# A change to a kernel

A Trainium2 kernel in Tile. Each change is traced through the code before it is run; then its result is given, and at the end why.

## The inputs

From the reference program:

~~~python
kernel_name = 'mk_cond_resid_d2_seqx_r2_4a87ed'
_drawn_inputs = setup_inputs
def setup_inputs(seed: int=0):
    np.random.seed(seed)
    _w = jnp.asarray
    def _rec_inputs():
        import jax
        import jax.numpy as jnp
        _rk = jax.random.key(seed)
        x = -0.000125 + 0.9999 * jax.random.normal(jax.random.fold_in(_rk, 1), (4, 1024, 512), jnp.float32)
        _lenS = 1024 - jax.random.randint(jax.random.fold_in(_rk, 7), (4,), 0, max(1, 1024 // 4) + 1, jnp.int32)
        _lenS2 = 1024 - jax.random.randint(jax.random.fold_in(_rk, 8), (4,), 0, max(1, 1024 // 4) + 1, jnp.int32)
        cond_1024 = 0.00513981 + 1.0024 * jax.random.normal(jax.random.fold_in(_rk, 11), (4, 512), jnp.float32)
        return (x, cond_1024)
    x, cond_1024 = _rec_inputs()
    def _L0_cond_setup():
        import jax, jax.numpy as jnp
        import numpy as np
        IN_FEATURES = 512
        OUT_FEATURES = 512
        BATCH = 32
        SEQ = 512
        EPS = 1e-08
        key = jax.random.key(seed)
        k1, k2, k3 = jax.random.split(key, 3)
        Efou = jax.random.normal(k1, (BATCH, SEQ, IN_FEATURES), dtype=jnp.float32)
        y = jax.random.normal(k2, (BATCH, IN_FEATURES), dtype=jnp.float32)
        weight = jax.random.normal(k3, (IN_FEATURES, OUT_FEATURES), dtype=jnp.float32)
        return {'Efou': Efou, 'y': y, 'weight': weight}
    _L0_cond_all = _L0_cond_setup()
    _L0_cond_in = {k: v for k, v in _L0_cond_all.items() if k in ('weight',)}
    del _L0_cond_all
    def _L1_cond_setup():
        import jax, jax.numpy as jnp
        import numpy as np
        D, HS, HE, E, K = (512, 1024, 512, 8, 2)
        B, T = (4, 512)
        N_SHARED = 1
        key = jax.random.key(seed)
        ks = jax.random.split(key, 9)
        g = lambda k, shape, s: jax.random.normal(k, shape, jnp.float32) * s
        return {'x': g(ks[0], (B, T, D), 1.0), 't_emb': g(ks[1], (B, D), 1.0), 'router_W': g(ks[2], (2 * D, E), 0.01), 'router_bias': jnp.zeros((E,), jnp.float32), 'w1': g(ks[3], (D, HS), 0.02), 'w3': g(ks[4], (D, HS), 0.02), 'w2': g(ks[5], (HS, D), 0.02), 'W1e': g(ks[6], (E, D, HE), 0.02), 'W2e': g(ks[7], (E, HE, D), 0.02)}
    _L1_cond_all = _L1_cond_setup()
    _L1_cond_in = {k: v for k, v in _L1_cond_all.items() if k in ('router_W', 'router_bias', 'w1', 'w3', 'w2', 'W1e', 'W2e')}
    del _L1_cond_all
    return {'x': x, 'cond_1024': cond_1024, 'L0_cond_weight': _L0_cond_in['weight'], 'L1_cond_router_W': _L1_cond_in['router_W'], 'L1_cond_router_bias': _L1_cond_in['router_bias'], 'L1_cond_w1': _L1_cond_in['w1'], 'L1_cond_w3': _L1_cond_in['w3'], 'L1_cond_w2': _L1_cond_in['w2'], 'L1_cond_W1e': _L1_cond_in['W1e'], 'L1_cond_W2e': _L1_cond_in['W2e']}
def setup_inputs(seed=0):
    import zlib
    import numpy as np
    out = dict(_drawn_inputs(seed))
    spreads = {'L1_cond_router_bias': (0.0, 0.769)}
    factors = {'L1_cond_router_W': 19.985}
    for name, (base, spread) in spreads.items():
        noise = np.random.default_rng([zlib.crc32(name.encode()), seed]).standard_normal(out[name].shape)
        drawn = base * np.exp(spread * noise) if base else spread * noise
        out[name] = jnp.asarray(drawn.astype(out[name].dtype))
    for name, factor in factors.items():
        out[name] = (out[name] * factor).astype(out[name].dtype)
    return out
~~~

## The kernel

This version passes the check below. Lines that stand in the diff are not repeated here, as marked.

~~~python
import math
from contextlib import ExitStack
import concourse.bass as bass
import concourse.tile as tile
# ... lines 5 to 20 stand in the diff
    tc: tile.TileContext,
    x: bass.AP,
    cond: bass.AP,
    w0: bass.AP,
    router_w: bass.AP,
    router_bias: bass.AP,
    w1: bass.AP,
    w3: bass.AP,
    w2: bass.AP,
    w1e: bass.AP,
    w2e: bass.AP,
    out: bass.AP,
):
    nc = tc.nc
# ... lines 35 to 188 stand in the diff
            t_logit[:, b : b + 1, :].to_broadcast([P, NS, E]),
# ... lines 190 to 290 stand in the diff
    "L0_cond_weight",
    "L1_cond_router_W",
    "L1_cond_router_bias",
    "L1_cond_w1",
    "L1_cond_w3",
    "L1_cond_w2",
    "L1_cond_W1e",
    "L1_cond_W2e",
]
_OUTS = [((4, 1024, 512), "float32")]
def kernel(**inputs):
    import numpy as _np
    import concourse.bacc as _bacc
    import concourse.tile as _tile
    from concourse import mybir as _mybir
    from concourse.bass_utils import run_bass_kernel_spmd as _run
    nc = _bacc.Bacc("TRN2", target_bir_lowering=False, num_devices=1)
    arrays, args = {}, []
    for name in _INS:
        a = _np.ascontiguousarray(inputs[name])
        arrays[f"in_{name}_dram"] = a
        args.append(nc.dram_tensor(f"in_{name}_dram", a.shape, _mybir.dt.from_np(a.dtype), kind="ExternalInput").ap())
    for i, (shape, dtype) in enumerate(_OUTS):
        dt = _mybir.dt.from_np(_np.dtype(dtype))
        args.append(nc.dram_tensor(f"out_{i}_dram", shape, dt, kind="ExternalOutput").ap())
    with _tile.TileContext(nc) as tc:
        kernel_body(tc, *args)
    r = _run(nc, [arrays], core_ids=[0])
    got = tuple(r.results[0][f"out_{i}_dram"] for i in range(len(_OUTS)))
    return got[0]
~~~

## The check

Each version is built for the chip and then run in the instruction-level simulator with its race detector on. The run must end, and the outputs must be finite and agree with the reference within bounds. A version can fail by a data race, a semaphore race, a deadlock, NaN or inf, wrong values, a read of memory that it has not written, or a refusal by the build. The simulator fills memory that was never written with NaN and refuses most reads of bytes that still belong to an earlier tile. Tile gives a tile its slot at its first write; tiles of one tag take their slots in the order in which the code first writes them, while other ready work may be reordered; a deadlock over slots is found when the kernel is built. The race detector takes semaphore waits and drains, with what follows from them, as order. Queue order serves between TensorE's matmuls and transposes, except in the row-tile case below; on another engine it does not order a compute instruction's write after an earlier compute instruction's read, whatever the distance. It also counts as data races, when nothing orders them, two engines on one PSUM bank and 32-partition quadrant, reads included; two matmuls from different row tiles of one tiling mode into one bank and quadrant; and two Pool instructions in which different Q7 cores both read or both write the same 16 partitions, the cores being counted from each operand's start partition. A wait on an engine's compute instruction covers its earlier compute instructions. Most reads of SBUF or PSUM bytes last written under another tensor's name are refused, padding included.

## Change 1, to the kernel above

~~~diff
--- before.py
+++ after.py
@@ -5,16 +5,20 @@
 from concourse import mybir
 from concourse._compat import with_exitstack
 from concourse.bass import ds, ts
-from concourse.masks import make_identity
 FP = mybir.dt.float32
+I32 = mybir.dt.int32
+U32 = mybir.dt.uint32
 AF = mybir.ActivationFunctionType
 ALU = mybir.AluOpType
 AX = mybir.AxisListType
 P = 128
+Q = 32
 TB = 512
+GS = 256
 EPS = 1e-8
 DENOM_MIN = 1e-9
 LOWEST = -3.0e38
+TAIL = 2
 @with_exitstack
 def kernel_body(
     ctx: ExitStack,
@@ -35,154 +39,196 @@
     B, S, D = x.shape
     HS = w1.shape[1]
     E, _, HE = w1e.shape
+    N = B * S
     KC = D // P
-    NB = B * S // TB
+    NB = N // TB
     NS = TB // P
+    NT = N // P
     BPB = S // TB
-    NHALF = HS // HE
+    HSC = HS // P
     HC = HE // P
+    SUB = GS // P
+    SEGS = GS // Q
+    NSLOT = 2 * N // GS + E - 1
+    ROWS = NSLOT * GS
+    LINES = ROWS // Q
     scale = 1.0 / math.sqrt(D)
     third = 1.0 / 3.0
-    x_r = x.rearrange("b (c s p) d -> (b c) p s d", s=NS, p=P)
-    out_r = out.rearrange("b (c s p) d -> (b c) p s d", s=NS, p=P)
+    early = NB - TAIL
+    x_f = x.rearrange("b s d -> (b s) d")
+    out_f = out.rearrange("b s d -> (b s) d")
+    ctx.enter_context(tc.manual_schedule())
     const = ctx.enter_context(tc.tile_pool(name="const", bufs=1))
-    resid = ctx.enter_context(tc.tile_pool(name="resid", bufs=1))
-    wpool = ctx.enter_context(tc.tile_pool(name="wpool", bufs=2))
-    hpool = ctx.enter_context(tc.tile_pool(name="hpool", bufs=2))
-    tmp = ctx.enter_context(tc.tile_pool(name="tmp", bufs=2))
+    big = ctx.enter_context(tc.tile_pool(name="big", bufs=early))
+    keep = ctx.enter_context(tc.tile_pool(name="keep", bufs=TAIL))
+    shw = ctx.enter_context(tc.tile_pool(name="shw", bufs=1))
+    dram = ctx.enter_context(tc.tile_pool(name="dram", bufs=1, space=bass.MemoryType.DRAM))
     ps_a = ctx.enter_context(tc.tile_pool(name="ps_a", bufs=4, space=bass.MemoryType.PSUM))
     ps_b = ctx.enter_context(tc.tile_pool(name="ps_b", bufs=4, space=bass.MemoryType.PSUM))
     def bank_a(name):
         return ps_a.tile([P, TB], FP, tag="a", name=name)
     def bank_b(name):
         return ps_b.tile([P, TB], FP, tag="b", name=name)
-    cond_sb = const.tile([B, D], FP, name="cond_sb")
-    nc.sync.dma_start(out=cond_sb, in_=cond)
-    w0_sb = wpool.tile([P, KC, D], FP, tag="w3", name="w0_sb")
-    nc.sync.dma_start(out=w0_sb, in_=w0.rearrange("(k p) o -> p k o", p=P))
-    rw_sb = const.tile([P, 2 * KC, E], FP, name="rw_sb")
-    nc.sync.dma_start(out=rw_sb, in_=router_w.rearrange("(k p) e -> p k e", p=P))
+    x1_d = dram.tile([N, D], FP, name="x1_d")
+    ys_d = dram.tile([ROWS, D], FP, name="ys_d")
+    base_d = dram.tile([early * TB, D], FP, name="base_d")
+    tok_d = dram.tile([ROWS, 1], I32, name="tok_d")
+    x1_segs = x1_d.rearrange("n (g c) -> (n g) c", c=P)
+    def rows_to_features(eng, tile_ap, dram_2d):
+        v = dram_2d.rearrange("(g k j) o -> g j k o", g=KC, k=KC, j=Q)
+        for g in range(KC):
+            eng.dma_start(out=tile_ap[ts(g, Q)], in_=v[g])
+    def load_segments(eng, tile_ap, dram_rows):
+        v = dram_rows.rearrange("(q i) (g c) -> g i q c", i=Q, c=P)
+        for g in range(KC):
+            eng.dma_start(out=tile_ap[ts(g, Q)], in_=v[g])
+    def store_segments(eng, dram_rows, tile_ap):
+        v = dram_rows.rearrange("(q i) (g c) -> g i q c", i=Q, c=P)
+        for g in range(KC):
+            eng.dma_start(out=v[g], in_=tile_ap[ts(g, Q)])
+    idx = [const.tile([P, NT], I32, name=f"idx{i}") for i in range(2)]
+    gate = [const.tile([P, NT], FP, name=f"gate{i}") for i in range(2)]
+    owner = const.tile([1, NSLOT], I32, name="owner")
+    toks = const.tile([P, LINES], I32, name="toks")
+    rw_sb = const.tile([P, 2, KC, E], FP, name="rw_sb")
     bias_sb = const.tile([P, E], FP, name="bias_sb")
-    nc.sync.dma_start(out=bias_sb, in_=router_bias.partition_broadcast(P))
-    acc, xT = [], []
-    for blk in range(NB):
-        a = resid.tile([P, NS, D], FP, tag=f"acc{blk}", name=f"acc{blk}")
-        nc.gpsimd.dma_start(out=a, in_=x_r[blk])
-        acc.append(a)
-        xT.append(resid.tile([P, KC, TB], FP, tag=f"xT{blk}", name=f"xT{blk}"))
-    def load_unit(u):
-        wa = wpool.tile([P, KC, HE], FP, tag="wa", name=f"wa{u}")
-        wb = wpool.tile([P, HC, D], FP, tag="wb", name=f"wb{u}")
-        wg = None
-        if u < NHALF:
-            wg = wpool.tile([P, KC, HE], FP, tag="w3", name=f"wg{u}")
-            cols = ts(u, HE)
-            first, second = w1[:, cols], w2[cols, :]
-            nc.sync.dma_start(out=wg, in_=w3[:, cols].rearrange("(k p) h -> p k h", p=P))
-        else:
-            first, second = w1e[u - NHALF], w2e[u - NHALF]
-        nc.sync.dma_start(out=wa, in_=first.rearrange("(k p) h -> p k h", p=P))
-        nc.sync.dma_start(out=wb, in_=second.rearrange("(k p) d -> p k d", p=P))
-        return wa, wg, wb
-    ident = const.tile([P, P], FP, name="ident")
-    make_identity(nc, ident)
-    falling = const.tile([P, NB * NS, E], FP, name="falling")
-    for e in range(E):
-        nc.gpsimd.memset(falling[:, :, e : e + 1], float(E - e))
-    condT = const.tile([P, KC, B], FP, name="condT")
-    ysT = const.tile([P, KC, B], FP, name="ysT")
-    ys2 = const.tile([P, KC, B], FP, name="ys2")
+    score = const.tile([P, NT, E], FP, name="score")
+    dmod = const.tile([P, KC * B], FP, name="dmod")
+    t_logit = const.tile([P, B, E], FP, name="t_logit")
+    w1_sb = shw.tile([P, KC, HS], FP, name="w1_sb")
+    w3_sb = shw.tile([P, KC, HS], FP, name="w3_sb")
+    w2_sb = shw.tile([P, HSC, D], FP, name="w2_sb")
+    lin_ctx = ctx.enter_context(ExitStack())
+    lin0 = lin_ctx.enter_context(tc.tile_pool(name="lin0", bufs=1))
+    lseg = lin_ctx.enter_context(tc.tile_pool(name="lseg", bufs=3))
+    lin = lin_ctx.enter_context(tc.tile_pool(name="lin", bufs=2))
+    cond_sb = lin0.tile([B, D], FP, name="cond_sb")
+    cond_p = lin0.tile([B, KC, P], FP, name="cond_p")
+    ident4 = lin0.tile([B, B], FP, name="ident4")
+    w0_sb = lin0.tile([P, KC, D], FP, name="w0_sb")
+    condT = lin0.tile([P, KC, B], FP, name="condT")
+    ysT = lin0.tile([P, KC, B], FP, name="ysT")
+    ys2 = lin0.tile([P, KC, B], FP, name="ys2")
+    var = lin0.tile([P, KC * B], FP, name="var")
+    newt = lin0.tile([P, KC * B], FP, name="newt")
+    prod = lin0.tile([P, KC, B, E], FP, name="prod")
+    segs, xTs, x1T = {}, {}, {}
+    def load_x(eng, blk):
+        segs[blk] = lseg.tile([P, TB // Q, P], FP, tag="seg", name=f"seg{blk}")
+        load_segments(eng, segs[blk], x_f[ts(blk, TB)])
+    nc.gpsimd.dma_start(out=cond_sb, in_=cond)
+    rows_to_features(nc.sync, w0_sb, w0)
+    load_x(nc.scalar, 0)
+    nc.gpsimd.memset(ident4, 0.0)
+    nc.gpsimd.affine_select(
+        out=ident4, in_=ident4, compare_op=ALU.not_equal, fill=1.0, base=0, pattern=[[-1, B]], channel_multiplier=1
+    )
+    ones = const.tile([P, 2 * P], FP, name="ones")
+    nc.gpsimd.memset(ones, 1.0)
+    for r in range(2):
+        rows_to_features(nc.gpsimd, rw_sb[:, r], router_w[ts(r, D)])
+    nc.gpsimd.dma_start(out=bias_sb, in_=router_bias.partition_broadcast(P))
+    load_x(nc.sync, 1)
+    nc.vector.tensor_copy(
+        cond_p.rearrange("b k (g j) -> b g k j", g=KC), cond_sb.rearrange("b (g k j) -> b g k j", g=KC, k=KC)
+    )
     pc = bank_b("pc")
     for k in range(KC):
-        nc.tensor.transpose(pc[:, ds(k * B, B)], cond_sb[:, ts(k, P)], ident[:B, :B])
+        nc.tensor.transpose(pc[:, ds(k * B, B)], cond_p[:, k], ident4)
     nc.vector.tensor_copy(condT, pc[:, : KC * B].rearrange("p (k b) -> p k b", b=B))
     nc.vector.tensor_scalar(ysT, condT, scale, None, ALU.mult)
     nc.vector.tensor_tensor(ys2, ysT, ysT, ALU.mult)
-    w0sq = hpool.tile([P, KC, D], FP, tag="h", name="w0sq")
-    nc.vector.tensor_tensor(w0sq, w0_sb, w0_sb, ALU.mult)
-    pd = bank_b("pd")
-    for oc in range(KC):
+    before = const.tile([P, P], FP, name="before")
+    nc.gpsimd.memset(before, 0.0)
+    nc.gpsimd.affine_select(
+        out=before, in_=before, compare_op=ALU.is_ge, fill=1.0, base=0, pattern=[[-1, P]], channel_multiplier=1
+    )
+    falling = const.tile([P, NT, E], FP, name="falling")
+    for e in range(E):
+        nc.gpsimd.memset(falling[:, :, e : e + 1], float(E - e))
+    steps = const.tile([P, NSLOT], FP, name="steps")
+    nc.gpsimd.iota(steps, pattern=[[1, NSLOT]], base=0, channel_multiplier=0, allow_small_or_imprecise_dtypes=True)
+    token = const.tile([P, NT], I32, name="token")
+    nc.gpsimd.iota(token, pattern=[[P, NT]], base=0, channel_multiplier=1)
+    part = const.tile([P, 1], FP, name="part")
+    for g in range(KC):
+        nc.gpsimd.memset(part[ts(g, Q)], float(g))
+    nc.gpsimd.memset(toks, 0)
+    nc.gpsimd.dma_start(out=tok_d.rearrange("(p c) o -> p (c o)", p=P), in_=toks[:, : ROWS // P])
+    def by_chunk(ap):
+        return ap.rearrange("p (g k j) -> p k g j", g=KC, k=KC)
+    def new_wm(b):
+        return lin.tile([P, KC, KC, P], FP, tag="wm", name=f"wm{b}")
+    def modulate(wm, b, k):
+        nc.vector.tensor_scalar(
+            wm[:, k].rearrange("p k (g j) -> p k g j", g=KC),
+            by_chunk(w0_sb[:, k, :]),
+            ysT[:, k, b : b + 1],
+            None,
+            ALU.mult,
+        )
+    def new_xT(blk):
+        xTs[blk] = lin.tile([P, KC, TB], FP, tag="xT", name=f"xT{blk}")
+    def turn_x(blk, k):
+        nc.vector.transpose(xTs[blk][:, k, :], segs[blk][:, :, ts(k, Q)])
+    w0sq = keep.tile([P, KC, KC, P], FP, tag="keep", name="w0sq")
+    wms = {0: new_wm(0)}
+    new_xT(0)
+    for k in range(KC):
+        modulate(wms[0], 0, k)
+        turn_x(0, k)
+        nc.scalar.activation(
+            w0sq[:, k].rearrange("p k (g j) -> p k g j", g=KC), by_chunk(w0_sb[:, k, :]), AF.Square
+        )
+    for k in range(KC):
+        nc.vector.tensor_tensor(
+            prod[:, k],
+            condT[:, k, :].unsqueeze(2).to_broadcast([P, B, E]),
+            rw_sb[:, 1, k, :].unsqueeze(1).to_broadcast([P, B, E]),
+            ALU.mult,
+        )
+    def norm():
+        pd = bank_b("pd")
+        for oc in range(KC):
+            for k in range(KC):
+                nc.tensor.matmul(
+                    pd[:, ds(oc * B, B)], lhsT=w0sq[:, k, oc, :], rhs=ys2[:, k, :], start=(k == 0), stop=(k == KC - 1)
+                )
+        pt = bank_b("pt")
         for k in range(KC):
             nc.tensor.matmul(
-                pd[:, ds(oc * B, B)],
-                lhsT=w0sq[:, k, ts(oc, P)],
-                rhs=ys2[:, k, :],
+                pt[:, : B * E],
+                lhsT=ones[:, :P],
+                rhs=prod[:, k].rearrange("p b e -> p (b e)"),
                 start=(k == 0),
                 stop=(k == KC - 1),
             )
-    var = const.tile([P, KC * B], FP, name="var")
-    dmod = const.tile([P, KC * B], FP, name="dmod")
-    newt = const.tile([P, KC * B], FP, name="newt")
-    nc.vector.tensor_scalar(var, pd[:, : KC * B], EPS, None, ALU.add)
-    nc.scalar.activation(newt, var, AF.Sqrt)
-    nc.vector.reciprocal(dmod, newt)
-    nc.vector.tensor_tensor(newt, dmod, dmod, ALU.mult)
-    nc.vector.tensor_tensor(newt, newt, var, ALU.mult)
-    nc.vector.tensor_scalar(newt, newt, -0.5, 1.5, ALU.mult, ALU.add)
-    nc.vector.tensor_tensor(dmod, dmod, newt, ALU.mult)
-    condB = hpool.tile([P, KC, B, P], FP, tag="h", name="condB")
-    for k in range(KC):
-        nc.vector.tensor_copy(condB[:, k], condT[:, k, :].unsqueeze(2).to_broadcast([P, B, P]))
-    pt = bank_b("pt")
-    for b in range(B):
-        for k in range(KC):
-            nc.tensor.matmul(
-                pt[:, ds(b * E, E)],
-                lhsT=condB[:, k, b, :],
-                rhs=rw_sb[:, KC + k, :],
-                start=(k == 0),
-                stop=(k == KC - 1),
-            )
-    t_logit = const.tile([P, B, E], FP, name="t_logit")
-    nc.vector.tensor_copy(t_logit, pt[:, : B * E].rearrange("p (b e) -> p b e", e=E))
-    score = const.tile([P, NB * NS, E], FP, name="score")
-    def modulated(b):
-        wm = hpool.tile([P, KC, D], FP, tag="h", name=f"wm{b}")
-        for k in range(KC):
-            nc.vector.tensor_scalar(wm[:, k, :], w0_sb[:, k, :], ysT[:, k, b : b + 1], None, ALU.mult)
-        return wm
-    def x_transpose(blk):
-        for k in range(KC):
-            pb = bank_b(f"pxt{blk}_{k}")
-            for s in range(NS):
-                nc.tensor.transpose(pb[:, ts(s, P)], acc[blk][:, s, ts(k, P)], ident)
-            nc.scalar.copy(xT[blk][:, k, :], pb)
-    def linear(blk, wm):
+        nc.vector.tensor_scalar(var, pd[:, : KC * B], EPS, None, ALU.add)
+        nc.scalar.activation(newt, var, AF.Sqrt)
+        nc.vector.reciprocal(dmod, newt)
+        nc.vector.tensor_tensor(newt, dmod, dmod, ALU.mult)
+        nc.vector.tensor_tensor(newt, newt, var, ALU.mult)
+        nc.vector.tensor_scalar(newt, newt, -0.5, 1.5, ALU.mult, ALU.add)
+        nc.vector.tensor_tensor(dmod, dmod, newt, ALU.mult)
+        nc.vector.tensor_copy(t_logit, pt[:, : B * E].rearrange("p (b e) -> p b e", e=E))
+    def residual(blk, oc, pa):
         b = blk // BPB
-        pas = []
-        for oc in range(KC):
-            pa = bank_a(f"pl{blk}_{oc}")
-            for k in range(KC):
-                nc.tensor.matmul(
-                    pa,
-                    lhsT=wm[:, k, ts(oc, P)],
-                    rhs=xT[blk][:, k, :],
-                    start=(k == 0),
-                    stop=(k == KC - 1),
-                )
-            pas.append(pa)
-        for oc in range(KC):
-            nc.vector.scalar_tensor_tensor(
-                xT[blk][:, oc, :],
-                pas[oc],
-                dmod[:, ds(oc * B + b, 1)],
-                xT[blk][:, oc, :],
-                ALU.mult,
-                ALU.add,
-            )
-    def route_and_turn(blk):
+        nc.vector.scalar_tensor_tensor(
+            x1T[blk][:, oc, :], pa, dmod[:, ds(oc * B + b, 1)], xTs[blk][:, oc, :], ALU.mult, ALU.add
+        )
+    def route(blk):
         b = blk // BPB
         pr = bank_b(f"pr{blk}")
         for s in range(NS):
             for k in range(KC):
                 nc.tensor.matmul(
                     pr[:, ds(s * E, E)],
-                    lhsT=xT[blk][:, k, ts(s, P)],
-                    rhs=rw_sb[:, k, :],
+                    lhsT=x1T[blk][:, k, ts(s, P)],
+                    rhs=rw_sb[:, 0, k, :],
                     start=(k == 0),
                     stop=(k == KC - 1),
                 )
-        logit = tmp.tile([P, NS, E], FP, tag="logit", name=f"logit{blk}")
+        logit = lin.tile([P, NS, E], FP, tag="logit", name=f"logit{blk}")
         nc.vector.tensor_tensor(
             logit,
             pr[:, : NS * E].rearrange("p (s e) -> p s e", e=E),
@@ -190,101 +236,363 @@
             ALU.add,
         )
         nc.scalar.activation(score[:, ts(blk, NS), :], logit, AF.Sigmoid)
-        for s in range(NS):
-            pb = bank_b(f"px1{blk}_{s}")
+    def turn_back(blk):
+        back = lin.tile([P, TB // Q, P], FP, tag="back", name=f"back{blk}")
+        for k in range(KC):
+            nc.vector.transpose(back[:, :, ts(k, Q)], x1T[blk][:, k, :])
+        store_segments(nc.sync, x1_d[ts(blk, TB)], back)
+    for blk in range(NB):
+        b = blk // BPB
+        if blk >= early:
+            x1T[blk] = keep.tile([P, KC, TB], FP, tag="keep", name=f"x1T{blk}")
+        else:
+            x1T[blk] = big.tile([P, KC, TB], FP, tag="big", name=f"x1T{blk}")
+        pas = [bank_a(f"pl{blk}_{oc}") for oc in range(KC)]
+        def product(oc, k):
+            nc.tensor.matmul(
+                pas[oc], lhsT=wms[b][:, k, oc, :], rhs=xTs[blk][:, k, :], start=(k == 0), stop=(k == KC - 1)
+            )
+        if blk == 0:
             for k in range(KC):
-                nc.tensor.transpose(pb[:, ts(k, P)], xT[blk][:, k, ts(s, P)], ident)
-            nc.scalar.copy(acc[blk][:, s, :], pb)
-    units = [load_unit(0)]
-    wm = modulated(0)
-    x_transpose(0)
-    for blk in range(NB):
-        linear(blk, wm)
+                for oc in range(KC):
+                    product(oc, k)
+            norm()
         if blk + 1 < NB:
-            x_transpose(blk + 1)
-            if (blk + 1) % BPB == 0:
-                wm = modulated((blk + 1) // BPB)
-        route_and_turn(blk)
-    NT = NB * NS
-    sel = const.tile([P, NT, E], FP, name="sel")
-    hit = const.tile([P, NT, E], FP, name="hit")
-    one = const.tile([P, NT, E], FP, name="one")
-    two = const.tile([P, NT, E], FP, name="two")
-    gate = const.tile([P, NT, E], FP, name="gate")
-    top = const.tile([P, NT], FP, name="top")
-    den = const.tile([P, NT], FP, name="den")
-    live = const.tile([P, NT], FP, name="live")
+            new_xT(blk + 1)
+        if (blk + 1) % BPB == 0 and blk + 1 < NB:
+            wms[b + 1] = new_wm(b + 1)
+        for oc in range(KC):
+            if blk > 0:
+                for k in range(KC):
+                    product(oc, k)
+            if blk + 1 < NB:
+                turn_x(blk + 1, oc)
+                if (blk + 1) % BPB == 0:
+                    modulate(wms[b + 1], b + 1, oc)
+            residual(blk, oc, pas[oc])
+        if blk + 2 < NB:
+            load_x(nc.sync, blk + 2)
+        if blk > 0:
+            route(blk - 1)
+            turn_back(blk - 1)
+        if blk == 1:
+            rows_to_features(nc.sync, w1_sb, w1)
+        if blk == 2:
+            rows_to_features(nc.sync, w3_sb, w3)
+        if blk == 3:
+            nc.sync.dma_start(out=w2_sb, in_=w2.rearrange("(k p) d -> p k d", p=P))
     def wide(v):
         return v.unsqueeze(2).to_broadcast([P, NT, E])
+    later = {}
+    rt_ctx = ctx.enter_context(ExitStack())
+    def row_tile(name):
+        return later["row"].tile([P, D], FP, tag="row", name=name)
+    def open_pools():
+        lin_ctx.close()
+        for name, bufs in (("hpool", 3), ("tmp", 2), ("row", 18)):
+            later[name] = ctx.enter_context(tc.tile_pool(name=name, bufs=bufs))
+        rt = rt_ctx.enter_context(tc.tile_pool(name="rt", bufs=1))
+        for name in ("sel", "hit", "one", "two"):
+            later[name] = rt.tile([P, NT, E], FP, name=name)
+        for name in ("picked", "run"):
+            later[name] = rt.tile([P, E, NT], FP, name=name)
+        for name in ("top", "den", "live", "half"):
+            later[name] = rt.tile([P, NT], FP, name=name)
+        for name in ("cnt", "shift", "ns", "upto"):
+            later[name] = rt.tile([P, E], FP, name=name)
+        later["last"] = rt.tile([P, E + 1], FP, name="last")
+        later["full"] = rt.tile([P, E, N // GS], FP, name="full")
+        later["edge"] = rt.tile([P, N // GS], FP, name="edge")
+        later["own"] = rt.tile([P, NSLOT, E], FP, name="own")
+        later["ownf"] = rt.tile([P, NSLOT], FP, name="ownf")
+        later["high"] = rt.tile([P, NT], I32, name="high")
+        later["low"] = rt.tile([P, NT], I32, name="low")
+        later["addr"] = [rt.tile([P, NT], I32, name=f"addr{i}") for i in range(2)]
+        later["toks_raw"] = rt.tile([P, LINES], I32, name="toks_raw")
     def pick(onehot):
+        sel, hit, top = later["sel"], later["hit"], later["top"]
         nc.vector.tensor_reduce(top, sel, AX.X, ALU.max)
         nc.vector.tensor_tensor(hit, sel, wide(top), ALU.is_equal)
         nc.vector.tensor_tensor(hit, hit, falling, ALU.mult)
         nc.vector.tensor_reduce(top, hit, AX.X, ALU.max)
         nc.vector.tensor_tensor(onehot, falling, wide(top), ALU.is_equal)
-    def gates():
-        nc.vector.tensor_tensor(
-            sel, score, bias_sb.unsqueeze(1).to_broadcast([P, NT, E]), ALU.add
-        )
-        pick(one)
+    def pick_first():
+        nc.vector.tensor_tensor(later["sel"], score, bias_sb.unsqueeze(1).to_broadcast([P, NT, E]), ALU.add)
+        pick(later["one"])
+    def pick_second():
+        one, two, sel = later["one"], later["two"], later["sel"]
         nc.vector.scalar_tensor_tensor(sel, one, LOWEST, sel, ALU.mult, ALU.add)
         pick(two)
-        nc.vector.tensor_tensor(one, one, two, ALU.add)
-        nc.vector.tensor_tensor(two, one, score, ALU.mult)
-        nc.vector.tensor_reduce(den, two, AX.X, ALU.add)
+    def count():
+        one, two, picked, run, last, cnt = (later[n] for n in ("one", "two", "picked", "run", "last", "cnt"))
+        nc.vector.tensor_tensor(picked.rearrange("p e t -> p t e"), one, two, ALU.add)
+        nc.vector.tensor_tensor_scan(
+            run.rearrange("p e t -> p (e t)"), ones, picked.rearrange("p e t -> p (e t)"), 0.0, ALU.mult, ALU.add
+        )
+        nc.vector.memset(last[:, 0:1], 0.0)
+        nc.vector.tensor_copy(last[:, 1:].unsqueeze(2), run[:, :, NT - 1 : NT])
+        nc.vector.tensor_tensor(cnt, last[:, 1:], last[:, :E], ALU.subtract)
+    def across():
+        pp = bank_a("pp")
+        later["pp"] = pp
+        nc.tensor.matmul(pp[:, :E], lhsT=before, rhs=later["cnt"], start=True, stop=True)
+        nc.tensor.matmul(pp[:, ds(E, E)], lhsT=ones[:, :P], rhs=later["cnt"], start=True, stop=True)
+    def slots_of_experts():
+        pp, cnt, shift, last, edge, full, ns, upto, own, ownf = (
+            later[n] for n in ("pp", "cnt", "shift", "last", "edge", "full", "ns", "upto", "own", "ownf")
+        )
+        nc.vector.tensor_tensor(shift, pp[:, :E], last[:, :E], ALU.subtract)
+        nc.vector.tensor_copy(cnt, pp[:, ds(E, E)])
+        nc.vector.tensor_scalar(edge, steps[:, : N // GS], float(GS), None, ALU.mult)
+        nc.vector.tensor_tensor(
+            full,
+            cnt.unsqueeze(2).to_broadcast([P, E, N // GS]),
+            edge.unsqueeze(1).to_broadcast([P, E, N // GS]),
+            ALU.is_gt,
+        )
+        nc.vector.tensor_reduce(ns, full, AX.X, ALU.add)
+        nc.vector.tensor_tensor_scan(upto, ones[:, :E], ns, 0.0, ALU.mult, ALU.add)
+        nc.vector.tensor_tensor(
+            own,
+            steps.unsqueeze(2).to_broadcast([P, NSLOT, E]),
+            upto.unsqueeze(1).to_broadcast([P, NSLOT, E]),
+            ALU.is_ge,
+        )
+        nc.vector.tensor_reduce(ownf, own, AX.X, ALU.add)
+        nc.vector.tensor_scalar(owner, ownf[0:1, :], float(E - 1), None, ALU.min)
+    def positions():
+        run, picked, shift, upto, ns, hit, top = (
+            later[n] for n in ("run", "picked", "shift", "upto", "ns", "hit", "top")
+        )
+        nc.vector.tensor_tensor(upto, upto, ns, ALU.subtract)
+        nc.vector.scalar_tensor_tensor(shift, upto, float(GS), shift, ALU.mult, ALU.add)
+        nc.vector.tensor_tensor(run, run, picked, ALU.subtract)
+        nc.vector.tensor_tensor(run, run, shift.unsqueeze(2).to_broadcast([P, E, NT]), ALU.add)
+        for onehot, i in ((later["one"], 0), (later["two"], 1)):
+            nc.vector.tensor_tensor(hit, onehot, run.rearrange("p e t -> p t e"), ALU.mult)
+            nc.vector.tensor_reduce(top, hit, AX.X, ALU.add)
+            nc.vector.tensor_copy(idx[i], top)
+    def addresses():
+        high, low = later["high"], later["low"]
+        for i in range(2):
+            nc.vector.tensor_scalar(high, idx[i], 5, None, ALU.arith_shift_right)
+            nc.vector.tensor_scalar(low, idx[i], Q - 1, None, ALU.bitwise_and)
+            nc.vector.scalar_tensor_tensor(later["addr"][i], low, float(LINES), high, ALU.mult, ALU.add)
+    def gates():
+        hit, den, live, top, half = (later[n] for n in ("hit", "den", "live", "top", "half"))
+        for onehot, g in ((later["one"], gate[0]), (later["two"], gate[1])):
+            nc.vector.tensor_tensor(hit, onehot, score, ALU.mult)
+            nc.vector.tensor_reduce(g, hit, AX.X, ALU.add)
+        nc.vector.tensor_tensor(den, gate[0], gate[1], ALU.add)
         nc.vector.tensor_scalar(live, den, DENOM_MIN, None, ALU.is_gt)
         nc.vector.tensor_scalar(den, den, DENOM_MIN, None, ALU.add)
         nc.vector.reciprocal(top, den)
         nc.vector.tensor_tensor(top, top, live, ALU.mult)
-        nc.vector.tensor_scalar(live, live, -0.5, 0.5, ALU.mult, ALU.add)
-        nc.vector.tensor_tensor(gate, two, wide(top), ALU.mult)
-        nc.vector.tensor_tensor(one, one, wide(live), ALU.mult)
-        nc.vector.tensor_tensor(gate, gate, one, ALU.add)
-        nc.vector.tensor_scalar(gate, gate, third, None, ALU.mult)
-    def first_products(w, blk, name):
-        ps = bank_a(name)
+        nc.vector.tensor_scalar(half, live, -0.5, 0.5, ALU.mult, ALU.add)
+        for g in gate:
+            nc.vector.tensor_tensor(g, g, top, ALU.mult)
+            nc.vector.tensor_tensor(g, g, half, ALU.add)
+            nc.vector.tensor_scalar(g, g, third, None, ALU.mult)
+    scatters = []
+    def scatter():
+        for t in range(NT):
+            for i in range(2):
+                ins = nc.gpsimd.indirect_dma_start(
+                    out=tok_d,
+                    out_offset=bass.IndirectOffsetOnAxis(ap=later["addr"][i][:, t : t + 1].bitcast(U32), axis=0),
+                    in_=token[:, t : t + 1],
+                    in_offset=None,
+                    bounds_check=ROWS - 1,
+                )
+                for other in scatters:
+                    tc.declare_no_dep(ins.ins, other.ins, reason="positions are distinct")
+                scatters.append(ins)
+    def read_tokens():
+        raw = later["toks_raw"]
+        v = tok_d.rearrange("(i l) o -> i (l o)", i=Q)
+        for g in range(KC):
+            nc.sync.dma_start(out=raw[ts(g, Q)], in_=v)
+    def segment_index():
+        nc.vector.tensor_scalar(toks, later["toks_raw"], float(KC), part, ALU.mult, ALU.add)
+    held = {}
+    def fetch_row(t, rows_d):
+        held[t] = row_tile(f"row{t}")
+        nc.sync.dma_start(out=held[t], in_=rows_d[ts(t, P)])
+    class Shared:
+        py = {}
+        def __init__(self, blk, hc):
+            self.blk, self.hc = blk, hc
+        def products(self):
+            blk, hc = self.blk, self.hc
+            if hc == 0:
+                self.py[blk] = [bank_b(f"ps{blk}_{s}") for s in range(NS)]
+            p1 = bank_a(f"p1_{blk}_{hc}")
+            for k in range(KC):
+                nc.tensor.matmul(
+                    p1, lhsT=w1_sb[:, k, ts(hc, P)], rhs=x1T[blk][:, k, :], start=(k == 0), stop=(k == KC - 1)
+                )
+            p3 = bank_a(f"p3_{blk}_{hc}")
+            for k in range(KC):
+                nc.tensor.matmul(
+                    p3, lhsT=w3_sb[:, k, ts(hc, P)], rhs=x1T[blk][:, k, :], start=(k == 0), stop=(k == KC - 1)
+                )
+            self.p1, self.p3 = p1, p3
+        def activate(self):
+            blk, hc = self.blk, self.hc
+            act = later["tmp"].tile([P, TB], FP, tag="act", name=f"act{blk}_{hc}")
+            nc.scalar.activation(act, self.p1, AF.Silu)
+            self.h = later["hpool"].tile([P, TB], FP, tag="h", name=f"h{blk}_{hc}")
+            nc.vector.tensor_tensor(self.h, act, self.p3, ALU.mult)
+        def first(self):
+            self.products()
+            self.activate()
+        def second(self):
+            blk, hc = self.blk, self.hc
+            for s in range(NS):
+                nc.tensor.matmul(
+                    self.py[blk][s],
+                    lhsT=self.h[:, ts(s, P)],
+                    rhs=w2_sb[:, hc, :],
+                    start=(hc == 0),
+                    stop=(hc == HSC - 1),
+                )
+            if blk < early and HSC - 1 > hc >= HSC - 1 - NS:
+                fetch_row(blk * NS + hc - (HSC - 1 - NS), x1_d)
+            if hc == HSC - 1:
+                for s in range(NS):
+                    t = blk * NS + s
+                    r = held.pop(t)
+                    nc.vector.scalar_tensor_tensor(r, self.py[blk][s], third, r, ALU.mult, ALU.add)
+                    if blk < early:
+                        nc.scalar.dma_start(out=base_d[ts(t, P)], in_=r)
+                    else:
+                        nc.sync.dma_start(out=out_f[ts(t, P)], in_=r)
+    weights, rows, xg = {}, {}, {}
+    def fetch_weights(j):
+        ev = nc.values_load(owner[0:1, j : j + 1], engines=[mybir.EngineType.SP], min_val=0, max_val=E - 1)
+        wa = big.tile([P, KC, HE], FP, tag="big", name=f"wa{j}")
+        wb = big.tile([P, HC, D], FP, tag="big", name=f"wb{j}")
+        va = w1e.rearrange("e (g k j) h -> e g j k h", g=KC, k=KC, j=Q)
+        for g in range(KC):
+            nc.sync.dma_start(out=wa[ts(g, Q)], in_=va[ds(ev, 1), g][0])
+        nc.sync.dma_start(out=wb, in_=w2e.rearrange("e (k p) d -> e p k d", p=P)[ds(ev, 1)][0])
+        weights[j] = (wa, wb)
+    def gather_rows(j):
+        seg = later["xseg"].tile([P, SEGS, P], FP, tag="xseg", name=f"xseg{j}")
+        for q in range(SEGS):
+            c = j * SEGS + q
+            nc.gpsimd.indirect_dma_start(
+                out=seg[:, q, :],
+                out_offset=None,
+                in_=x1_segs,
+                in_offset=bass.IndirectOffsetOnAxis(ap=toks[:, c : c + 1].bitcast(U32), axis=0),
+                bounds_check=N * KC - 1,
+            )
+        rows[j] = seg
+    def turn_rows(j):
+        xg[j] = later["xg"].tile([P, KC, GS], FP, tag="xg", name=f"xg{j}")
         for k in range(KC):
-            nc.tensor.matmul(
-                ps, lhsT=w[0][:, k, ts(w[1], P)], rhs=xT[blk][:, k, :], start=(k == 0), stop=(k == KC - 1)
+            nc.vector.transpose(xg[j][:, k, :], rows[j][:, :, ts(k, Q)])
+    class Slot:
+        def __init__(self, j):
+            self.j = j
+        def first(self):
+            j = self.j
+            if j + 1 < NSLOT:
+                turn_rows(j + 1)
+            self.h = later["hs"].tile([P, HC, GS], FP, tag="hs", name=f"hs{j}")
+            per = TB // GS
+            for hp in range(HC // per):
+                ph = ps_a.tile([P, per, GS], FP, tag="a", name=f"ph{j}_{hp}")
+                for i in range(per):
+                    for k in range(KC):
+                        nc.tensor.matmul(
+                            ph[:, i],
+                            lhsT=weights[j][0][:, k, ts(hp * per + i, P)],
+                            rhs=xg[j][:, k, :],
+                            start=(k == 0),
+                            stop=(k == KC - 1),
+                        )
+                nc.scalar.activation(self.h[:, ts(hp, per), :], ph, AF.Gelu)
+            if j + 3 < NSLOT:
+                gather_rows(j + 3)
+        def second(self):
+            j = self.j
+            for s in range(SUB):
+                py = bank_b(f"py{j}_{s}")
+                for hc in range(HC):
+                    nc.tensor.matmul(
+                        py, lhsT=self.h[:, hc, ts(s, P)], rhs=weights[j][1][:, hc, :], start=(hc == 0), stop=(hc == HC - 1)
+                    )
+                r = row_tile(f"yr{j}_{s}")
+                nc.vector.tensor_copy(r, py)
+                nc.scalar.dma_start(out=ys_d[ds(j * GS + s * P, P)], in_=r)
+            if j + 3 < NSLOT:
+                fetch_weights(j + 3)
+    picks = {}
+    def gather_picks(t):
+        fetch_row(t, base_d if t < early * NS else x1_d)
+        picks[t] = [row_tile(f"y{t}_{i}") for i in range(2)]
+        for i in range(2):
+            nc.gpsimd.indirect_dma_start(
+                out=picks[t][i],
+                out_offset=None,
+                in_=ys_d,
+                in_offset=bass.IndirectOffsetOnAxis(ap=idx[i][:, t : t + 1].bitcast(U32), axis=0),
+                bounds_check=ROWS - 1,
             )
-        return ps
-    def stage1(u, blk):
-        wa, wg, _ = units[u]
-        h = hpool.tile([P, HC, TB], FP, tag="h", name=f"h{u}_{blk}")
-        for hc in range(HC):
-            p1 = first_products((wa, hc), blk, f"p1_{u}_{blk}_{hc}")
-            if wg is None:
-                nc.scalar.activation(h[:, hc, :], p1, AF.Gelu)
-            else:
-                p3 = first_products((wg, hc), blk, f"p3_{u}_{blk}_{hc}")
-                act = tmp.tile([P, TB], FP, tag="act", name=f"act{u}_{blk}_{hc}")
-                nc.scalar.activation(act, p1, AF.Silu)
-                nc.vector.tensor_tensor(h[:, hc, :], act, p3, ALU.mult)
-        return h
-    def stage2(u, blk, h):
-        wb = units[u][2]
-        for s in range(NS):
-            py = bank_b(f"py_{u}_{blk}_{s}")
-            for hc in range(HC):
-                nc.tensor.matmul(
-                    py, lhsT=h[:, hc, ts(s, P)], rhs=wb[:, hc, :], start=(hc == 0), stop=(hc == HC - 1)
-                )
-            t = blk * NS + s
-            weight = third if u < NHALF else gate[:, t, u - NHALF : u - NHALF + 1]
-            nc.vector.scalar_tensor_tensor(
-                acc[blk][:, s, :], py, weight, acc[blk][:, s, :], ALU.mult, ALU.add
-            )
-            if u == NHALF + E - 1:
-                nc.sync.dma_start(out=out_r[blk][:, s, :], in_=acc[blk][:, s, :])
-    jobs = [(u, blk) for u in range(NHALF + E) for blk in range(NB)]
-    h = stage1(*jobs[0])
-    gates()
-    for i, (u, blk) in enumerate(jobs):
-        if blk == 0 and u + 1 < NHALF + E:
-            units.append(load_unit(u + 1))
-        ahead = stage1(*jobs[i + 1]) if i + 1 < len(jobs) else None
-        stage2(u, blk, h)
-        h = ahead
+    def add_picks(t):
+        for i, y in enumerate(picks.pop(t)):
+            nc.vector.scalar_tensor_tensor(held[t], y, gate[i][:, t : t + 1], held[t], ALU.mult, ALU.add)
+        if t < early * NS:
+            nc.sync.dma_start(out=out_f[ts(t, P)], in_=held.pop(t))
+    def open_slot_pools():
+        rt_ctx.close()
+        for name, bufs in (("hs", 2), ("xg", 2), ("xseg", 3)):
+            later[name] = ctx.enter_context(tc.tile_pool(name=name, bufs=bufs))
+    units = [Shared(blk, hc) for blk in range(early) for hc in range(HSC)]
+    units += [Slot(j) for j in range(NSLOT)]
+    late = len(units)
+    units += [Shared(blk, hc) for blk in range(early, NB) for hc in range(HSC)]
+    tasks = {u: [] for u in range(len(units))}
+    for u, work in (
+        (1, [pick_first]),
+        (2, [pick_second]),
+        (3, [count]),
+        (5, [across, slots_of_experts]),
+        (6, [positions]),
+        (7, [addresses, scatter]),
+        (9, [gates]),
+        (3 * HSC, [lambda: fetch_weights(0)]),
+        (3 * HSC + 1, [read_tokens]),
+        (3 * HSC + 3, [segment_index, open_slot_pools]),
+        (3 * HSC + 4, [lambda: gather_rows(0)]),
+        (4 * HSC, [lambda: gather_rows(1)]),
+        (4 * HSC + 1, [lambda: fetch_weights(1)]),
+        (5 * HSC, [lambda: gather_rows(2)]),
+        (5 * HSC + 4, [lambda: turn_rows(0)]),
+        (early * HSC, [lambda: fetch_weights(2)]),
+    ):
+        tasks[u] += work
+    share = early * NS // TAIL
+    for blk in range(early, NB):
+        at = late + (blk - early) * HSC
+        mine = [blk * NS + s for s in range(NS)] + [(blk - early) * share + i for i in range(share)]
+        for i, t in enumerate(mine):
+            u = at + 1 + i * (HSC - 2) // len(mine)
+            tasks[u].append(lambda t=t: gather_picks(t))
+            tasks[u + 1].insert(0, lambda t=t: add_picks(t))
+    units[0].products()
+    route(NB - 1)
+    turn_back(NB - 1)
+    open_pools()
+    units[0].activate()
+    for u in range(1, len(units)):
+        units[u].first()
+        units[u - 1].second()
+        for task in tasks[u]:
+            task()
+    units[-1].second()
 _INS = [
     "x",
     "cond_1024",
~~~

### Trace

1. Hunks in order.
 - Constants: Q=32, GS=256, TAIL=2. Derived: N=4096, NB=8, NT=32, HSC=8, NSLOT=39, ROWS=9984, LINES=312, early=6.
 - Pools: `big` (6 slots), `keep` (2), `shw`, DRAM tiles, PSUM tags a and b (4 each), and `lin0`, `lseg`, `lin`, closed later.
 - Transposes move from TensorE to 32x32 `nc.vector.transpose`, with a permuted feature order.
 - Routing adds counts, positions, a token scatter into `tok_d` and slot owners.
 - Dense experts become 39 gathered slots. Outputs are combined by gathers from `ys_d`.
 - The tail is a hand-ordered list of units and tasks.

2. Space in bytes. `const`: 512 (idx, gate) +156+1248+256+32+1024+64+128+1024+512+1024+156+128+4 = 6268. `big` 49152, `keep` 16384, `shw` 49152, giving 120956. `lin0` 13136, `lseg` 24576, `lin` 2*(8192+8192+8192+128)=49408, giving 208076. The Trainium skill's SBUF page gives about 208 KiB usable, so about 4,700 remain before padding. Rounding some small tiles costs at most a few hundred. Later phases: 120956+47104+10560 (`rt`), or +28672 (slot pools), both smaller. It fits. PSUM is 4+4 banks.

3. Does the feature order agree everywhere? `load_segments` puts x[row q*32+i, g*128+c] at partition g*32+i, [q,c]. `turn_x` transposes columns k*32+j, so xT[g*32+j,k,q*32+i] is feature g*128+k*32+j. `rows_to_features` uses "(g k j) o -> g j k o", the same feature. `modulate` writes wm[:,k,oc,g*32+j] from output feature g*128+oc*32+j, so `pa` for oc lands in xT's order. `cond_p` is permuted likewise before its transpose, and w0sq too, so dmod column oc*B+b matches. `turn_back` is the inverse, and `store_segments` restores rows. Expert `va` has the same order; w2 and w2e keep (k p), matching hidden chunks of 128. Consistent.

4. Time logits: prod[p,k,b,e] summed over p by an all-ones lhsT and over k by accumulation gives the sum on every partition. The 32 columns are read as (b e). Correct.

5. Routing arithmetic. `before`: p-f>=0 keeps 0, otherwise 1, so it is 1 for f>p: a strict prefix over partitions. `run` scans 256 = E*NT elements against `ones` of 256 columns. cnt[e]=last[e+1]-last[e], with last[0] memset. Shift is prefix minus last[e], plus 256*(upto-ns). Exclusive run plus shift is a distinct position per pick. `full` counts edges 0,256,...,3840 below cnt, which is the ceiling; 16 edges cover 4096. Total slots are at most 32+7=39. `owner` counts upto<=step and caps at 7. All integers stay far below 2^24. Gates: score/den when live, otherwise 0.5, times a third, as before.

6. Token table. addr = (idx&31)*312+(idx>>5). Reading `tok_d` as 32 rows of 312 gives raw[i,l]= token of position 32*l+i, copied to four quadrants. toks = 4*token+g indexes `x1_segs` rows (n g), maximum 16383, within bounds. Slot j column q reads c=8j+q, last 311. Padding positions hold 0 from the zero store `toks[:, :78]`, 128*78=9984, so no unwritten read. All 39 slots store 2*128 rows, so `ys_d` is fully written before the late gathers.

7. Do the 64 scatters race? `tc.declare_no_dep(ins.ins, other.ins, ...)` drops edges only between scatters, whose addresses are distinct by step 5. Against the zero store, the first scatter must wait, and the Pool sequencer issues later ones after that wait. `read_tokens` must wait for all 64. No line drops read-to-scatter edges. Whether the history keeps every scatter as a writer is not printed; the loop over all earlier scatters implies edges to each. This stays the main doubt.

8. Slots of `big`: x1T0..5 fill six. wa0, wb0 at unit 24 need x1T0 and x1T1, last read by units up to 15. Pair 1 at unit 33 needs x1T2, x1T3, last read at 31. Pair 2 at unit 48 needs x1T4, x1T5; unit 47's products are already issued. Thereafter `fetch_weights(j+3)` follows slot j's second. `keep`: w0sq, x1T6, then x1T7 in w0sq's slot, read last by `norm` in block 0. No cycle.

9. PSUM tag b: Shared allocates four `py` tiles at hc==0 but writes them first in `second()`, after the previous block's last `second()` has evacuated its four. Slots use one at a time. Tag a: p1, p3 per unit, plus `pp` at unit 5, whose readers come at once. `pp` holds two single-matmul groups in disjoint columns; the second start clears bits, not data. `ph` has two sequential groups in one bank, the first finished before the second starts, so per the PSUM page its data stay.

10. `row` pool, 18 slots. Late offsets i*6//16 give groups 3,3,2,3,3,2, each three rows: at most 9 new rows plus up to four own rows held. `insert(0, ...)` places adds before the next gathers, and the last add at at+7 precedes `units[at+7].second()`. Each own t is in `held` when popped. Early blocks fetch at hc 3..6 and pop at 7. No KeyError, no deadlock.

11. `xseg`: gather j+3 reuses the segment of j, turned one unit earlier. xg has 2 slots: turn j+1 replaces j-1, whose products were issued. `open_slot_pools` at 27 follows `segment_index` in the same list, and gather 0 is at 28. `rt_ctx` is topmost when closed, so the order is LIFO.

12. Pipeline of blocks: `load_x(blk+2)` reuses blk-1's segment after its turns. wm for b+1 replaces b-1. Block 0's `norm()` precedes `residual(0,...)`, so dmod exists.

13. Operand rules. The int32 shift and mask keep integer input and output. `toks` uses one immediate and one fp32 pointer scalar. GpSimd touches no PSUM. Every two-SBUF-input VectorE operation starts at partition 0, so no quadrant mismatch. `part` memsets are disjoint by quadrant. VectorE instructions reading PSUM take one PSUM input. The `nc.sync` and `nc.scalar` DMAs stay far below 65,535 descriptors per engine. `nc.vector.transpose` takes a 3-D view of 16 or 8 blocks against a flat view; the counts match. The Trainium skill does not say what the builder asks of the ranks.

14. Weighing. No line found gives a wrong value, an unwritten read, a slot cycle or an illegal operand. Doubts rank: ordering of `read_tokens` after all scatters (possible race), then a builder refusal over transpose views or space. The riskiest new access is the `tok_d` scatter followed by its read; distinct positions and the undropped read edges close it. The forecast is a pass.

Verdict before the run: it passes the check (chance of passing: 75 in 100).

### Result

The version passed the check.

## Why change 1 passed

A near version deadlocked:

~~~text
DeadlockException: Deadlock detected!
Tile pp_916 (needed by I-917, InstMatmult from kernel.py::338) is waiting for a slot of tag 'b' of pool 'ps_b' (bufs=4); all of that tag's slots are held by ps0_0_719, ps0_1_720, ps0_2_721, ps0_3_722.
If the tiles on a line above must be live at the same time, raise bufs= for their tag or give some of them another tag.
  line 624, in kernel: with _tile.TileContext(nc) as tc:
~~~

From that version to this one:

~~~diff
--- before.py
+++ after.py
@@ -334,5 +334,5 @@
         nc.vector.tensor_tensor(cnt, last[:, 1:], last[:, :E], ALU.subtract)
     def across():
-        pp = ps_b.tile([P, TB], FP, tag="b", name="pp")
+        pp = bank_a("pp")
         later["pp"] = pp
         nc.tensor.matmul(pp[:, :E], lhsT=before, rhs=later["cnt"], start=True, stop=True)
~~~

The most fragile place is the PSUM tag of `pp`. At unit 5 the loop runs `units[u].first()`, then `units[u - 1].second()`, then the tasks `across` and `slots_of_experts`. By then `units[0].second()` has written block 0's four `ps0_*` tiles in tag `b`. They stay live until the reads under `if hc == HSC - 1`, in `units[7].second()`, which the loop reaches only at u = 8. Tag `b` has four slots, so it is full at unit 5.

The near version took `pp` from `ps_b`. Its message says so: `pp_916` waits for tag `b`, all held by `ps0_0_719` to `ps0_3_722`. Their release needs second products that the code issues after `pp`'s matmul on the same engine. That makes the cycle.

Here `pp = bank_a("pp")` draws on tag `a`, where each `Shared` unit takes only `p1` and `p3`. At unit 5 the slots can hold units 4 and 5, whose readers, the `Silu` activation and the multiply by `self.p3`, are already issued and depend on nothing after `pp`. The readers of `pp` follow in the same task list.

The deciding rule comes from the message and the code: a tile needs a free slot at its first write, and when all slots of its tag are held, not every holder's release may lie behind that write. The passing run shows that this order builds and gives right values in the simulator.

On a chip. No chip run of this version is shown, and a pass in the simulator leaves that open.

The trace in hindsight. The forecast was right. Step 9 decided it: it put `pp` in tag `a` beside `p1` and `p3`, with "whose readers come at once". It did not say that the four `py` tiles fill tag `b` from unit 1 to unit 8, so the reason that tag `a` is needed was missing. Its closing step named the `tok_d` scatter as riskiest instead. The space sums, slot counts, unit numbers and gather groups recount correctly. Step 7 rested on a guess that the builder gives the read an edge to every scatter, step 2 on the size of the rounding, and step 13 on what the builder asks of transpose ranks. The pass settles only that the read is ordered after the scatters, that the tiles fit and that the ranks are accepted, for this build and simulator.

To carry over. When a hand-ordered schedule keeps accumulators live across several units, count the slots of their PSUM tag at each task inserted between those units, and check that at least one slot of a new tile's tag is free or is freed by work that does not lie behind its first write.
